# A change to a kernel

A Trainium2 kernel in Tile for eight cores. Each change is traced through the code before it is run; then its result is given, and at the end why.

## The inputs

From the reference program:

~~~python
kernel_name = 'mk_seq_postln_d1_jaxref_r8_44db34'
~~~

The reference program's inputs, by name, type and shape, before any split over the cores:

~~~text
L0_attn_hidden_states: bfloat16 [2, 1024, 512]
L0_attn_up_w: bfloat16 [128, 512]
L0_attn_gate_w: bfloat16 [128, 512]
L0_attn_local_point: bfloat16 [128]
L0_attn_local_approx_output: bfloat16 [512, 128]
L0_attn_fuse_weight: bfloat16 [512, 128, 6]
L0_attn_discount_factor: bfloat16 [6]
L0_attn_ffn_gate_w: bfloat16 [1248, 512]
L0_attn_ffn_up_w: bfloat16 [1248, 512]
L0_attn_ffn_down_w: bfloat16 [512, 1248]
L0_ffn_c1_w: bfloat16 [16, 512]
L0_ffn_c2_w: bfloat16 [1792, 16]
L0_ffn_w1: bfloat16 [1792, 512]
L0_ffn_w2t: bfloat16 [1792, 512]
~~~

## The kernel

This version passes the check below.

~~~python
import concourse.bass as bass
from concourse import mybir
from concourse.masks import make_identity
from concourse.replica_groups import get_dma_mask_from_physical, logical_to_physical_core_id
from concourse.libnrt import PhysicalAddress
BF = mybir.dt.bfloat16
F32 = mybir.dt.float32
ACT = mybir.ActivationFunctionType
OP = mybir.AluOpType
AX = mybir.AxisListType
def input_shard_spec():
    return {"L0_attn_hidden_states": (None, ("core_a", "core_b", "hbm"), None)}
def kernel(tc, ins, outs):
    nc = tc.nc
    out = outs[0]
    H, S, F, G, I = 512, 128, 1248, 6, 1792
    hs = ins["L0_attn_hidden_states"]
    gw, uw, lp = ins["L0_attn_gate_w"], ins["L0_attn_up_w"], ins["L0_attn_local_point"]
    lao, fuse, disc = ins["L0_attn_local_approx_output"], ins["L0_attn_fuse_weight"], ins["L0_attn_discount_factor"]
    fg, fu, fd = ins["L0_attn_ffn_gate_w"], ins["L0_attn_ffn_up_w"], ins["L0_attn_ffn_down_w"]
    c1, c2, w1, w2 = ins["L0_ffn_c1_w"], ins["L0_ffn_c2_w"], ins["L0_ffn_w1"], ins["L0_ffn_w2t"]
    with (
        tc.sbuf_pool(name="const", bufs=1) as cp,
        tc.sbuf_pool(name="work", bufs=3) as wp,
        tc.sbuf_pool(name="small", bufs=4) as sp,
        tc.psum_pool(name="acc", bufs=2) as accp,
        tc.psum_pool(name="mm", bufs=4) as mmp,
        tc.psum_pool(name="tp", bufs=2) as tpp,
    ):
        xT = cp.tile([128, 4, 256], BF, name="xT")
        gwT = cp.tile([128, 4, S], BF, name="gwT")
        uwT = cp.tile([128, 4, S], BF, name="uwT")
        laoT = cp.tile([128, 1, H], BF, name="laoT")
        fgT = cp.tile([128, 4, F], BF, name="fgT")
        fuT = cp.tile([128, 4, F], BF, name="fuT")
        fdT = cp.tile([128, 10, H], BF, name="fdT")
        c1T = cp.tile([128, 4, 16], BF, name="c1T")
        w1T = cp.tile([128, 4, I], BF, name="w1T")
        w2n = cp.tile([128, 14, H], BF, name="w2n")
        fun = cp.tile([128, 4, S, G], BF, name="fun")
        c2n = cp.tile([128, 14, 16], BF, name="c2n")
        lpb = cp.tile([128, 1], BF, name="lpb")
        dcb = cp.tile([128, G], BF, name="dcb")
        T = nc.sync.dma_start_transpose
        T(out=xT[:], in_=hs[:, :, :].rearrange("b t h -> (b t) h"))
        T(out=fgT[:, :, 0:256], in_=fg[0:256, :])
        T(out=fuT[:, :, 0:256], in_=fu[0:256, :])
        T(out=gwT[:], in_=gw[:, :])
        T(out=uwT[:], in_=uw[:, :])
        nc.gpsimd.dma_start(out=lpb[:], in_=lp.rearrange("(p o) -> p o", o=1))
        nc.gpsimd.dma_start(out=dcb[:], in_=disc[:].unsqueeze(0).to_broadcast([128, G]))
        for f0, f1 in ((256, 640), (640, 1248)):
            T(out=fgT[:, :, f0:f1], in_=fg[f0:f1, :])
            T(out=fuT[:, :, f0:f1], in_=fu[f0:f1, :])
        nc.scalar.dma_start(out=fun[:], in_=fuse.rearrange("(j p) s g -> p j s g", p=128))
        nc.scalar.dma_start(out=c2n[:], in_=c2.rearrange("(j p) r -> p j r", p=128))
        T(out=laoT[:], in_=lao[:, :])
        T(out=fdT[:, 0:9, :], in_=fd[:, 0:1152])
        T(out=fdT[:, 9:10, :], in_=fd[:, 1120:1248])
        T(out=c1T[:], in_=c1[:, :])
        w2v = w2.rearrange("(j p) d -> p j d", p=128)
        for i0, i1 in ((0, 512), (512, 1024), (1024, 1792)):
            T(out=w1T[:, :, i0:i1], in_=w1[i0:i1, :])
        nc.sync.dma_start(out=w2n[:, 0:8, :], in_=w2v[:, 0:8, :])
        nc.sync.dma_start(out=w2n[:, 8:14, :], in_=w2v[:, 8:14, :])
        ident = cp.tile([128, 128], BF, name="ident")
        make_identity(nc, ident[:])
        e6 = cp.tile([128, G], F32, name="e6")
        nc.scalar.activation(out=e6[:], in_=dcb[:], func=ACT.Exp, scale=-1.0)
        nh = cp.tile([128, 1], F32, name="nh")
        nc.vector.memset(nh[:], -0.5)
        lpf = cp.tile([128, 1], F32, name="lpf")
        nc.vector.tensor_copy(out=lpf[:], in_=lpb[:])
        c2x = cp.tile([128, 14, 48], BF, name="c2x")
        nc.gpsimd.memset(c2x[:], 0.0)
        nc.vector.tensor_copy(out=c2x[:, :, 0:16], in_=c2n[:])
        nc.vector.tensor_copy(out=c2x[:, :, 32:48], in_=c2n[:])
        c1x = cp.tile([128, 4, 48], BF, name="c1x")
        nc.gpsimd.memset(c1x[:], 0.0)
        nc.vector.tensor_copy(out=c1x[:, :, 0:16], in_=c1T[:])
        nc.vector.tensor_copy(out=c1x[:, :, 32:48], in_=c1T[:])
        wz = cp.tile([128, 512], BF, name="wz")
        nc.vector.memset(wz[:], 0.0)
        pw = mmp.tile([128, 512], F32, name="pw", tag="mm")
        for _ in range(11):
            nc.tensor.matmul(pw[:], lhsT=wz[:, 0:128], rhs=wz[:], start=True, stop=True)
        tm = cp.tile([128, 7, 256], BF, name="tm")
        def s_path():
            ps = mmp.tile([128, 2, 256], F32, name="ps", tag="mm")
            for k in range(4):
                nc.tensor.matmul(ps[:, 0, :], lhsT=gwT[:, k, :], rhs=xT[:, k, :], start=(k == 0), stop=(k == 3))
            for k in range(4):
                nc.tensor.matmul(ps[:, 1, :], lhsT=uwT[:, k, :], rhs=xT[:, k, :], start=(k == 0), stop=(k == 3))
            d = cp.tile([128, 256], F32, name="d")
            nc.vector.tensor_scalar(out=d[:], in0=ps[:, 0, :], scalar1=lpf[:], scalar2=None, op0=OP.subtract)
            nc.scalar.copy(out=tm[:, 6, :], in_=ps[:, 1, :])
            d2 = cp.tile([128, 256], F32, name="d2")
            nc.vector.tensor_tensor(out=d2[:], in0=d[:], in1=d[:], op=OP.mult)
            dk = cp.tile([128, 256], F32, name="dk")
            nc.vector.scalar_tensor_tensor(out=dk[:], in0=d2[:], scalar=6.25, in1=d[:], op0=OP.is_le, op1=OP.mult)
            prev = None
            for m in range(G):
                q = cp.tile([128, 256], F32, name=f"q{m}")
                if m == 0:
                    nc.vector.tensor_tensor(out=q[:], in0=ps[:, 1, :], in1=d[:], op=OP.mult)
                else:
                    nc.vector.tensor_tensor(out=q[:], in0=prev[:], in1=(dk if m == 4 else d)[:], op=OP.mult)
                nc.scalar.activation(out=tm[:, m, :], in_=q[:], func=ACT.Copy, scale=e6[:, m:m + 1])
                prev = q
        act = cp.tile([128, 10, 256], BF, name="act")
        for f in range(10):
            f0 = f * 128 if f < 9 else 1120
            pf = mmp.tile([128, 2, 256], F32, name="pf", tag="mm")
            for k in range(4):
                nc.tensor.matmul(pf[:, 0, :], lhsT=fgT[:, k, f0:f0 + 128], rhs=xT[:, k, :], start=(k == 0), stop=(k == 3))
            for k in range(4):
                nc.tensor.matmul(pf[:, 1, :], lhsT=fuT[:, k, f0:f0 + 128], rhs=xT[:, k, :], start=(k == 0), stop=(k == 3))
            sg = wp.tile([128, 256], F32, name="sg")
            nc.scalar.activation(out=sg[:], in_=pf[:, 0, :], func=ACT.Silu)
            nc.vector.tensor_tensor(out=act[:, f, :], in0=sg[:], in1=pf[:, 1, :], op=OP.mult)
            if f == 9:
                nc.vector.memset(act[0:32, f, :], 0.0)
            if f == 1:
                s_path()
        fuT6 = cp.tile([128, G, H], BF, name="fuT6")
        for g in range(G):
            pt = tpp.tile([128, 512], BF, name="pt", tag="tp")
            for j in range(4):
                nc.tensor.transpose(pt[:, j * 128:(j + 1) * 128], fun[:, j, :, g], ident[:])
            if g % 2:
                nc.vector.tensor_copy(out=fuT6[:, g, :], in_=pt[:])
            else:
                nc.scalar.copy(out=fuT6[:, g, :], in_=pt[:])
        c2T = cp.tile([48, I], BF, name="c2T")
        for c in range(4):
            n = 4 if c < 3 else 2
            pt = tpp.tile([128, 512], BF, name="pt", tag="tp")
            for j in range(n):
                nc.tensor.transpose(pt[0:48, j * 128:(j + 1) * 128], c2x[:, c * 4 + j, :], ident[:])
            nc.scalar.copy(out=c2T[:, c * 512:c * 512 + n * 128], in_=pt[0:48, 0:n * 128])
        accs = []
        for t in range(2):
            acc = accp.tile([128, 512], F32, name="acc", tag="acc")
            accs.append(acc)
            tok = slice(t * 128, (t + 1) * 128)
            nc.tensor.matmul(acc[:], lhsT=tm[:, 6, tok], rhs=laoT[:, 0, :], start=True, stop=False)
            for k in range(4):
                nc.tensor.matmul(acc[:, k * 128:(k + 1) * 128], lhsT=xT[:, k, tok], rhs=ident[:], start=False, stop=False)
            for m in range(G):
                nc.tensor.matmul(acc[:], lhsT=tm[:, m, tok], rhs=fuT6[:, m, :], start=False, stop=False)
            for f in range(10):
                nc.tensor.matmul(acc[:], lhsT=act[:, f, tok], rhs=fdT[:, f, :], start=False, stop=(f == 9))
        def layernorm(acc, dst):
            st = sp.tile([128, 6], F32, name="st")
            nc.vector.bn_stats(out=st[:], in_=acc[:])
            mv = sp.tile([128, 2], F32, name="mv")
            nc.vector.bn_aggr(out=mv[:], in_=st[:])
            rs = sp.tile([128, 1], F32, name="rs")
            ve = sp.tile([128, 1], F32, name="ve")
            nc.vector.tensor_scalar(out=ve[:], in0=mv[:, 1:2], scalar1=1e-5, scalar2=None, op0=OP.add)
            nc.gpsimd.tensor_tensor(out=rs[:], in0=ve[:], in1=nh[:], op=OP.pow)
            nc.vector.tensor_scalar(out=dst, in0=acc[:], scalar1=mv[:, 0:1], scalar2=rs[:], op0=OP.subtract, op1=OP.mult)
        ys = cp.tile([128, 2, H], BF, name="ys")
        zs, xlTs = [], []
        for t in range(2):
            xl = wp.tile([128, H], BF, name="xl")
            layernorm(accs[t], xl[:])
            pt = tpp.tile([128, 512], BF, name="pt", tag="tp")
            for k in range(4):
                nc.tensor.transpose(pt[:, k * 128:(k + 1) * 128], xl[:, k * 128:(k + 1) * 128], ident[:])
            xlT = wp.tile([128, 4, 128], BF, name="xlT")
            nc.scalar.copy(out=xlT[:], in_=pt[:])
            pz = mmp.tile([128, 512], F32, name="pz", tag="mm")
            for k in range(4):
                nc.tensor.matmul(pz[0:48, 0:128], lhsT=c1x[:, k, :], rhs=xlT[:, k, :], start=(k == 0), stop=(k == 3))
            z = wp.tile([48, 128], BF, name="z")
            nc.vector.tensor_copy(out=z[:], in_=pz[0:48, 0:128])
            nc.vector.tensor_tensor(out=z[32:48, :], in0=pz[32:48, 0:128], in1=z[32:48, :], op=OP.subtract)
            zs.append(z)
            xlTs.append(xlT)
        for t in range(2):
            z, xlT = zs[t], xlTs[t]
            acc = accp.tile([128, 512], F32, name="acc", tag="acc")
            hm = cp.tile([128, I], BF, name=f"hm{t}")
            if t == 0:
                hm0 = hm
            hmT = wp.tile([128, 14, 128], BF, name="hmT")
            for c in range(4):
                n = 512 if c < 3 else 256
                cs = slice(c * 512, c * 512 + n)
                pi = mmp.tile([128, 512], F32, name="pi", tag="mm")
                nc.tensor.matmul(pi[:, 0:n], lhsT=z[:], rhs=c2T[:, cs], start=True, stop=True)
                ph = mmp.tile([128, 512], F32, name="ph", tag="mm")
                for k in range(4):
                    nc.tensor.matmul(ph[:, 0:n], lhsT=xlT[:, k, :], rhs=w1T[:, k, cs], start=(k == 0), stop=(k == 3))
                bm = sp.tile([128, 16], F32, name="bm")
                piv = pi[:, 0:n].rearrange("p (b i) -> p b i", i=32)
                nc.vector.tensor_reduce(out=bm[:, 0:n // 32], in_=piv, axis=AX.X, op=OP.max)
                mk = wp.tile([128, 512], BF, name="mk")
                nc.vector.tensor_tensor(out=mk[:, 0:n].rearrange("p (b i) -> p b i", i=32), in0=piv,
                                        in1=bm[:, 0:n // 32].unsqueeze(2).to_broadcast([128, n // 32, 32]), op=OP.is_ge)
                hr = wp.tile([128, 512], BF, name="hr")
                nc.scalar.activation(out=hr[:, 0:n], in_=ph[:, 0:n], func=ACT.Relu)
                nc.vector.tensor_tensor(out=hm[:, cs], in0=hr[:, 0:n], in1=mk[:, 0:n], op=OP.mult)
                pt = tpp.tile([128, 512], BF, name="pt", tag="tp")
                for j in range(n // 128):
                    nc.tensor.transpose(pt[:, j * 128:(j + 1) * 128], hm[:, c * 512 + j * 128:c * 512 + (j + 1) * 128], ident[:])
                nc.scalar.copy(out=hmT[:, c * 4:c * 4 + n // 128, :].rearrange("p j t -> p (j t)"), in_=pt[:, 0:n])
                for j in range(n // 128):
                    jj = c * 4 + j
                    nc.tensor.matmul(acc[:], lhsT=hmT[:, jj, :], rhs=w2n[:, jj, :], start=(jj == 0), stop=(jj == 13))
                if c == 0:
                    for k in range(4):
                        nc.tensor.matmul(acc[:, k * 128:(k + 1) * 128], lhsT=xlT[:, k, :], rhs=ident[:], start=False, stop=False)
            layernorm(acc, ys[:, t, :])
        every = [cp.tile([128, 8, H], BF, name=f"every{t}") for t in range(2)]
        for t in range(2):
            nc.vector.tensor_copy(out=every[t][:, 0, 0:1], in_=hm0[:, 0:1])
        with tc.collective(replica_groups=[list(range(8))], shared_outs=[e[:] for e in every], sems=2) as cc:
            for t in range(2):
                ov = out[t, :, :].rearrange("(r p) d -> p r d", p=128)
                for arm in tc.SwitchCoreId([mybir.EngineType.Pool, mybir.EngineType.SP], n=128):
                    rank = arm.logical % 8
                    base = arm.logical - rank
                    dst = logical_to_physical_core_id(base)
                    masks = [get_dma_mask_from_physical(logical_to_physical_core_id(base + r), dst) for r in range(1, 8)]
                    if rank == 0:
                        nc.sync.dma_start(out=ov[:, 0, :], in_=ys[:, t, :])
                        if t == 0:
                            cc.wait_entry_barrier(synchronizes=[every[t][:]])
                        cc.wait_inc(cc.sems[t], sum(m.bit_count() for m in masks), acquire=[every[t][:]])
                        nc.sync.dma_start(out=ov[:, 1:8, :], in_=every[t][:, 1:8, :])
                    else:
                        pa = PhysicalAddress.from_phys(dst, node_id=arm.node_id_4)
                        assert pa.rid == arm.pa.rid
                        cc.remote_dma(every[t][:, rank, :], ys[:, t, :], remote_sem=cc.sems[t], pid=pa.pnc,
                                      routing_id=pa.rid, dma_engine_mask=masks[rank - 1])
~~~

## The check

Each version is built for the chip and then run in the instruction-level simulator with its race detector on. The run must end, and the outputs must be finite and agree with the reference within bounds. A version can fail by a data race, a semaphore race, a deadlock, NaN or inf, wrong values, a read of memory that it has not written, or a refusal by the build. The simulator fills memory that was never written with NaN and refuses most reads of bytes that still belong to an earlier tile. Tile gives a tile its slot at its first write; tiles of one tag take their slots in the order in which the code first writes them, while other ready work may be reordered; a deadlock over slots is found when the kernel is built.

## Change 1, to the kernel above

~~~diff
--- before.py
+++ after.py
@@ -8,12 +8,15 @@
 ACT = mybir.ActivationFunctionType
 OP = mybir.AluOpType
 AX = mybir.AxisListType
+ENG = mybir.EngineType
 def input_shard_spec():
     return {"L0_attn_hidden_states": (None, ("core_a", "core_b", "hbm"), None)}
 def kernel(tc, ins, outs):
     nc = tc.nc
     out = outs[0]
     H, S, F, G, I = 512, 128, 1248, 6, 1792
+    NB = 14
+    CH = NB * 32
     hs = ins["L0_attn_hidden_states"]
     gw, uw, lp = ins["L0_attn_gate_w"], ins["L0_attn_up_w"], ins["L0_attn_local_point"]
     lao, fuse, disc = ins["L0_attn_local_approx_output"], ins["L0_attn_fuse_weight"], ins["L0_attn_discount_factor"]
@@ -26,204 +29,228 @@
         tc.psum_pool(name="acc", bufs=2) as accp,
         tc.psum_pool(name="mm", bufs=4) as mmp,
         tc.psum_pool(name="tp", bufs=2) as tpp,
+        tc.manual_schedule(engines={ENG.PE, ENG.SP}),
     ):
-        xT = cp.tile([128, 4, 256], BF, name="xT")
-        gwT = cp.tile([128, 4, S], BF, name="gwT")
-        uwT = cp.tile([128, 4, S], BF, name="uwT")
-        laoT = cp.tile([128, 1, H], BF, name="laoT")
-        fgT = cp.tile([128, 4, F], BF, name="fgT")
-        fuT = cp.tile([128, 4, F], BF, name="fuT")
-        fdT = cp.tile([128, 10, H], BF, name="fdT")
-        c1T = cp.tile([128, 4, 16], BF, name="c1T")
-        w1T = cp.tile([128, 4, I], BF, name="w1T")
-        w2n = cp.tile([128, 14, H], BF, name="w2n")
-        fun = cp.tile([128, 4, S, G], BF, name="fun")
-        c2n = cp.tile([128, 14, 16], BF, name="c2n")
-        lpb = cp.tile([128, 1], BF, name="lpb")
-        dcb = cp.tile([128, G], BF, name="dcb")
+        def ct(shape, name, dt=BF):
+            return cp.tile(shape, dt, name=name)
+        xT = ct([128, 4, 256], "xT")
+        gwn, uwn = ct([128, H], "gwn"), ct([128, H], "uwn")
+        gwT, uwT = ct([128, 4, S], "gwT"), ct([128, 4, S], "uwT")
+        laon, laoT = ct([128, 4, S], "laon"), ct([128, H], "laoT")
+        fgT, fuT = ct([128, 4, F], "fgT"), ct([128, 4, F], "fuT")
+        fdT, fdn = ct([128, 10, H], "fdT"), ct([128, 4, 96], "fdn")
+        c1n, c1T = ct([16, H], "c1n"), ct([128, 4, 16], "c1T")
+        c2n, c2x, c2T = ct([32, 56 * 16], "c2n"), ct([32, 56, 32], "c2x"), ct([32, I], "c2T")
+        w1T, w2n = ct([128, 4, I], "w1T"), ct([128, 14, H], "w2n")
+        fun, fuT6 = ct([128, 4, S, G], "fun"), ct([128, G, H], "fuT6")
+        lpb, dcb = ct([128, 1], "lpb"), ct([128, G], "dcb")
+        ident, wz = ct([128, 128], "ident"), ct([128, 512], "wz")
         T = nc.sync.dma_start_transpose
+        nc.vector.memset(wz[:], 0.0)
         T(out=xT[:], in_=hs[:, :, :].rearrange("b t h -> (b t) h"))
-        T(out=fgT[:, :, 0:256], in_=fg[0:256, :])
-        T(out=fuT[:, :, 0:256], in_=fu[0:256, :])
-        T(out=gwT[:], in_=gw[:, :])
-        T(out=uwT[:], in_=uw[:, :])
+        nc.scalar.dma_start(out=gwn[:], in_=gw[:, :])
+        nc.scalar.dma_start(out=uwn[:], in_=uw[:, :])
         nc.gpsimd.dma_start(out=lpb[:], in_=lp.rearrange("(p o) -> p o", o=1))
         nc.gpsimd.dma_start(out=dcb[:], in_=disc[:].unsqueeze(0).to_broadcast([128, G]))
-        for f0, f1 in ((256, 640), (640, 1248)):
+        make_identity(nc, ident[:])
+        for f0, f1 in ((0, 256), (256, 768), (768, 1248)):
             T(out=fgT[:, :, f0:f1], in_=fg[f0:f1, :])
             T(out=fuT[:, :, f0:f1], in_=fu[f0:f1, :])
-        nc.scalar.dma_start(out=fun[:], in_=fuse.rearrange("(j p) s g -> p j s g", p=128))
-        nc.scalar.dma_start(out=c2n[:], in_=c2.rearrange("(j p) r -> p j r", p=128))
-        T(out=laoT[:], in_=lao[:, :])
+            if f0 == 256:
+                nc.sync.dma_start(out=fun[:], in_=fuse.rearrange("(j p) s g -> p j s g", p=128))
+        nc.sync.dma_start(out=laon[:], in_=lao.rearrange("(j p) s -> p j s", p=128))
+        nc.sync.dma_start(out=fdn[:], in_=fd[:, 1152:1248].rearrange("(j p) f -> p j f", p=128))
         T(out=fdT[:, 0:9, :], in_=fd[:, 0:1152])
-        T(out=fdT[:, 9:10, :], in_=fd[:, 1120:1248])
-        T(out=c1T[:], in_=c1[:, :])
+        nc.sync.dma_start(out=c1n[:], in_=c1[:, :])
+        nc.sync.dma_start(out=c2n[:], in_=c2.rearrange("(p j) r -> p (j r)", p=32))
         w2v = w2.rearrange("(j p) d -> p j d", p=128)
-        for i0, i1 in ((0, 512), (512, 1024), (1024, 1792)):
-            T(out=w1T[:, :, i0:i1], in_=w1[i0:i1, :])
+        T(out=w1T[:, :, 0:896], in_=w1[0:896, :])
+        T(out=w1T[:, :, 896:1792], in_=w1[896:1792, :])
         nc.sync.dma_start(out=w2n[:, 0:8, :], in_=w2v[:, 0:8, :])
         nc.sync.dma_start(out=w2n[:, 8:14, :], in_=w2v[:, 8:14, :])
-        ident = cp.tile([128, 128], BF, name="ident")
-        make_identity(nc, ident[:])
-        e6 = cp.tile([128, G], F32, name="e6")
-        nc.scalar.activation(out=e6[:], in_=dcb[:], func=ACT.Exp, scale=-1.0)
-        nh = cp.tile([128, 1], F32, name="nh")
-        nc.vector.memset(nh[:], -0.5)
-        lpf = cp.tile([128, 1], F32, name="lpf")
+        base, nd, e6 = ct([128, G], "base", F32), ct([128, G], "nd", F32), ct([128, G], "e6", F32)
+        nc.gpsimd.memset(base[:], 2.718281828459045)
+        nc.gpsimd.tensor_scalar(out=nd[:], in0=dcb[:], scalar1=-1.0, scalar2=None, op0=OP.mult)
+        nc.gpsimd.tensor_tensor(out=e6[:], in0=base[:], in1=nd[:], op=OP.pow)
+        lpf, eps = ct([128, 1], "lpf", F32), ct([128, 1], "eps", F32)
         nc.vector.tensor_copy(out=lpf[:], in_=lpb[:])
-        c2x = cp.tile([128, 14, 48], BF, name="c2x")
+        nc.vector.memset(eps[:], 1e-5)
         nc.gpsimd.memset(c2x[:], 0.0)
-        nc.vector.tensor_copy(out=c2x[:, :, 0:16], in_=c2n[:])
-        nc.vector.tensor_copy(out=c2x[:, :, 32:48], in_=c2n[:])
-        c1x = cp.tile([128, 4, 48], BF, name="c1x")
-        nc.gpsimd.memset(c1x[:], 0.0)
-        nc.vector.tensor_copy(out=c1x[:, :, 0:16], in_=c1T[:])
-        nc.vector.tensor_copy(out=c1x[:, :, 32:48], in_=c1T[:])
-        wz = cp.tile([128, 512], BF, name="wz")
-        nc.vector.memset(wz[:], 0.0)
-        pw = mmp.tile([128, 512], F32, name="pw", tag="mm")
-        for _ in range(11):
-            nc.tensor.matmul(pw[:], lhsT=wz[:, 0:128], rhs=wz[:], start=True, stop=True)
-        tm = cp.tile([128, 7, 256], BF, name="tm")
-        def s_path():
-            ps = mmp.tile([128, 2, 256], F32, name="ps", tag="mm")
-            for k in range(4):
-                nc.tensor.matmul(ps[:, 0, :], lhsT=gwT[:, k, :], rhs=xT[:, k, :], start=(k == 0), stop=(k == 3))
-            for k in range(4):
-                nc.tensor.matmul(ps[:, 1, :], lhsT=uwT[:, k, :], rhs=xT[:, k, :], start=(k == 0), stop=(k == 3))
-            d = cp.tile([128, 256], F32, name="d")
-            nc.vector.tensor_scalar(out=d[:], in0=ps[:, 0, :], scalar1=lpf[:], scalar2=None, op0=OP.subtract)
-            nc.scalar.copy(out=tm[:, 6, :], in_=ps[:, 1, :])
-            d2 = cp.tile([128, 256], F32, name="d2")
+        def mm(o, l, r, start=True, stop=True):
+            nc.tensor.matmul(o, lhsT=l, rhs=r, start=start, stop=stop)
+        def ptile():
+            return tpp.tile([128, 512], BF, name="pt", tag="tp")
+        def mtile(name):
+            return mmp.tile([128, 512], F32, name=name, tag="mm")
+        def transpose4(dst, src, np_, w, eng):
+            pt = ptile()
+            for j in range(4):
+                nc.tensor.transpose(pt[0:w, j * np_:(j + 1) * np_], src(j), ident[0:np_, 0:np_])
+            eng(out=dst, in_=pt[0:w, 0:4 * np_])
+        vcopy, acopy = nc.vector.tensor_copy, nc.scalar.copy
+        pw = mtile("pw")
+        for _ in range(7):
+            mm(pw[:], wz[:, 0:128], wz[:])
+        transpose4(gwT[:].rearrange("p j s -> p (j s)"), lambda j: gwn[:, j * 128:(j + 1) * 128], 128, 128, vcopy)
+        transpose4(uwT[:].rearrange("p j s -> p (j s)"), lambda j: uwn[:, j * 128:(j + 1) * 128], 128, 128, vcopy)
+        tm = ct([128, 7, 256], "tm")
+        ps = mmp.tile([128, 2, 256], F32, name="ps", tag="mm")
+        for i, w in enumerate((gwT, uwT)):
+            for k in range(4):
+                mm(ps[:, i, :], w[:, k, :], xT[:, k, :], k == 0, k == 3)
+        d, d2, dk = ct([128, 256], "d", F32), ct([128, 256], "d2", F32), ct([128, 256], "dk", F32)
+        nc.vector.tensor_scalar(out=d[:], in0=ps[:, 0, :], scalar1=lpf[:], scalar2=None, op0=OP.subtract)
+        prev = ct([128, 256], "q0", F32)
+        nc.vector.tensor_tensor(out=prev[:], in0=ps[:, 1, :], in1=d[:], op=OP.mult)
+        acopy(out=tm[:, 6, :], in_=ps[:, 1, :])
+        def powers():
+            q = prev
             nc.vector.tensor_tensor(out=d2[:], in0=d[:], in1=d[:], op=OP.mult)
-            dk = cp.tile([128, 256], F32, name="dk")
             nc.vector.scalar_tensor_tensor(out=dk[:], in0=d2[:], scalar=6.25, in1=d[:], op0=OP.is_le, op1=OP.mult)
-            prev = None
             for m in range(G):
-                q = cp.tile([128, 256], F32, name=f"q{m}")
-                if m == 0:
-                    nc.vector.tensor_tensor(out=q[:], in0=ps[:, 1, :], in1=d[:], op=OP.mult)
-                else:
-                    nc.vector.tensor_tensor(out=q[:], in0=prev[:], in1=(dk if m == 4 else d)[:], op=OP.mult)
+                if m:
+                    qn = ct([128, 256], f"q{m}", F32)
+                    nc.vector.tensor_tensor(out=qn[:], in0=q[:], in1=(dk if m == 4 else d)[:], op=OP.mult)
+                    q = qn
                 nc.scalar.activation(out=tm[:, m, :], in_=q[:], func=ACT.Copy, scale=e6[:, m:m + 1])
-                prev = q
-        act = cp.tile([128, 10, 256], BF, name="act")
-        for f in range(10):
-            f0 = f * 128 if f < 9 else 1120
+        act = ct([128, 10, 256], "act")
+        def ffn_up(f):
+            n = 128 if f < 9 else 96
             pf = mmp.tile([128, 2, 256], F32, name="pf", tag="mm")
-            for k in range(4):
-                nc.tensor.matmul(pf[:, 0, :], lhsT=fgT[:, k, f0:f0 + 128], rhs=xT[:, k, :], start=(k == 0), stop=(k == 3))
-            for k in range(4):
-                nc.tensor.matmul(pf[:, 1, :], lhsT=fuT[:, k, f0:f0 + 128], rhs=xT[:, k, :], start=(k == 0), stop=(k == 3))
+            for i, w in enumerate((fgT, fuT)):
+                for k in range(4):
+                    mm(pf[0:n, i, :], w[:, k, f * 128:f * 128 + n], xT[:, k, :], k == 0, k == 3)
             sg = wp.tile([128, 256], F32, name="sg")
-            nc.scalar.activation(out=sg[:], in_=pf[:, 0, :], func=ACT.Silu)
-            nc.vector.tensor_tensor(out=act[:, f, :], in0=sg[:], in1=pf[:, 1, :], op=OP.mult)
-            if f == 9:
-                nc.vector.memset(act[0:32, f, :], 0.0)
+            nc.scalar.activation(out=sg[0:n], in_=pf[0:n, 0, :], func=ACT.Silu)
+            nc.vector.tensor_tensor(out=act[0:n, f, :], in0=sg[0:n], in1=pf[0:n, 1, :], op=OP.mult)
+        def fuse_t(g):
+            transpose4(fuT6[:, g, :], lambda j: fun[:, j, :, g], 128, 128, acopy if g % 2 else vcopy)
+        for f in range(6):
+            ffn_up(f)
             if f == 1:
-                s_path()
-        fuT6 = cp.tile([128, G, H], BF, name="fuT6")
-        for g in range(G):
-            pt = tpp.tile([128, 512], BF, name="pt", tag="tp")
-            for j in range(4):
-                nc.tensor.transpose(pt[:, j * 128:(j + 1) * 128], fun[:, j, :, g], ident[:])
-            if g % 2:
-                nc.vector.tensor_copy(out=fuT6[:, g, :], in_=pt[:])
-            else:
-                nc.scalar.copy(out=fuT6[:, g, :], in_=pt[:])
-        c2T = cp.tile([48, I], BF, name="c2T")
+                powers()
+        for f in range(6, 10):
+            fuse_t(f - 6)
+            ffn_up(f)
+        fuse_t(4)
+        fuse_t(5)
+        transpose4(laoT[:], lambda j: laon[:, j, :], 128, 128, vcopy)
+        transpose4(fdT[0:96, 9, :], lambda j: fdn[:, j, :], 128, 96, vcopy)
+        accs = [accp.tile([128, 512], F32, name="acc", tag="acc") for _ in range(2)]
+        def s_part(t):
+            acc, tok = accs[t], slice(t * 128, (t + 1) * 128)
+            mm(acc[:], tm[:, 6, tok], laoT[:], True, False)
+            for k in range(4):
+                mm(acc[:, k * 128:(k + 1) * 128], xT[:, k, tok], ident[:], False, False)
+            for m in range(G):
+                mm(acc[:], tm[:, m, tok], fuT6[:, m, :], False, False)
+        def down(t, f0, f1):
+            acc, tok = accs[t], slice(t * 128, (t + 1) * 128)
+            for f in range(f0, f1):
+                n = 128 if f < 9 else 96
+                mm(acc[:], act[0:n, f, tok], fdT[0:n, f, :], False, f == 9)
+        def layernorm(acc, dst):
+            st, mv = sp.tile([128, 6], F32, name="st"), sp.tile([128, 2], F32, name="mv")
+            nc.vector.bn_stats(out=st[:], in_=acc[:])
+            nc.vector.bn_aggr(out=mv[:], in_=st[:])
+            sd, rs = sp.tile([128, 1], F32, name="sd"), sp.tile([128, 1], F32, name="rs")
+            nc.scalar.activation(out=sd[:], in_=mv[:, 1:2], func=ACT.Sqrt, bias=eps[:])
+            nc.vector.reciprocal(out=rs[:], in_=sd[:])
+            nc.vector.tensor_scalar(out=dst, in0=acc[:], scalar1=mv[:, 0:1], scalar2=rs[:], op0=OP.subtract, op1=OP.mult)
+        xls = [ct([128, H], f"xl{t}") for t in range(2)]
+        xlTs = [ct([128, 4, 128], f"xlT{t}") for t in range(2)]
+        zs = [ct([16, 128], f"z{t}") for t in range(2)]
+        def xl_t(t):
+            transpose4(xlTs[t][:].rearrange("p k t -> p (k t)"), lambda k: xls[t][:, k * 128:(k + 1) * 128], 128, 128, acopy)
+        def zmm(t):
+            pz = mtile("pz")
+            for k in range(4):
+                mm(pz[0:16, 0:128], c1T[:, k, :], xlTs[t][:, k, :], k == 0, k == 3)
+            acopy(out=zs[t][:], in_=pz[0:16, 0:128])
+        hms = [ct([128, I], f"hm{t}") for t in range(2)]
+        hmTs = [ct([128, 14, 128], f"hmT{t}") for t in range(2)]
+        def up2(t, c):
+            z, xlT, hm = zs[t], xlTs[t], hms[t]
+            cs = slice(c * CH, (c + 1) * CH)
+            pi, ph = mtile("pi"), mtile("ph")
+            mm(pi[:, 0:CH], z[:], c2T[0:16, cs])
+            for k in range(4):
+                mm(ph[:, 0:CH], xlT[:, k, :], w1T[:, k, cs], k == 0, k == 3)
+            bm = sp.tile([128, NB], F32, name="bm")
+            piv = pi[:, 0:CH].rearrange("p (b i) -> p b i", i=32)
+            nc.vector.tensor_reduce(out=bm[:], in_=piv, axis=AX.X, op=OP.max)
+            mk, hr = wp.tile([128, CH], BF, name="mk"), wp.tile([128, CH], BF, name="hr")
+            nc.vector.tensor_tensor(out=mk[:].rearrange("p (b i) -> p b i", i=32), in0=piv,
+                                    in1=bm[:].unsqueeze(2).to_broadcast([128, NB, 32]), op=OP.is_ge)
+            nc.scalar.activation(out=hr[:], in_=ph[:, 0:CH], func=ACT.Relu)
+            nc.vector.tensor_tensor(out=hm[:, cs], in0=hr[:], in1=mk[:], op=OP.mult)
+        accs2 = []
+        def hm_t(t, j0, j1):
+            pt = ptile()
+            for j in range(j0, j1):
+                nc.tensor.transpose(pt[:, (j - j0) * 128:(j - j0 + 1) * 128], hms[t][:, j * 128:(j + 1) * 128], ident[:])
+            acopy(out=hmTs[t][:, j0:j1, :].rearrange("p j t -> p (j t)"), in_=pt[:, 0:(j1 - j0) * 128])
+        def down2(t, j0, j1):
+            acc = accs2[t]
+            for j in range(j0, j1):
+                mm(acc[:], hmTs[t][:, j, :], w2n[:, j, :], j == 0, j == 13)
+                if j == 0:
+                    for k in range(4):
+                        mm(acc[:, k * 128:(k + 1) * 128], xlTs[t][:, k, :], ident[:], False, False)
+        s_part(0)
+        down(0, 0, 10)
+        layernorm(accs[0], xls[0][:])
+        s_part(1)
+        transpose4(c1T[:].rearrange("p j r -> p (j r)"), lambda j: c1n[:, j * 128:(j + 1) * 128], 16, 128, vcopy)
+        nc.vector.tensor_copy(out=c2x[:, :, 0:16], in_=c2n[:].rearrange("p (j r) -> p j r", r=16))
+        nc.vector.transpose(out=c2T[:].rearrange("r (p j) -> r j p", p=32), in_=c2x[:])
+        down(1, 0, 5)
+        xl_t(0)
+        down(1, 5, 9)
+        zmm(0)
+        down(1, 9, 10)
+        layernorm(accs[1], xls[1][:])
         for c in range(4):
-            n = 4 if c < 3 else 2
-            pt = tpp.tile([128, 512], BF, name="pt", tag="tp")
-            for j in range(n):
-                nc.tensor.transpose(pt[0:48, j * 128:(j + 1) * 128], c2x[:, c * 4 + j, :], ident[:])
-            nc.scalar.copy(out=c2T[:, c * 512:c * 512 + n * 128], in_=pt[0:48, 0:n * 128])
-        accs = []
+            up2(0, c)
+            if c == 2:
+                xl_t(1)
+            if c == 3:
+                zmm(1)
+        accs2.append(accp.tile([128, 512], F32, name="acc2", tag="acc"))
+        for c in range(4):
+            up2(1, c)
+        SEG = ((0, 3), (3, 7), (7, 10), (10, 14))
+        hm_t(0, *SEG[0])
+        hm_t(0, *SEG[1])
+        down2(0, *SEG[0])
+        hm_t(0, *SEG[2])
+        down2(0, *SEG[1])
+        hm_t(0, *SEG[3])
+        down2(0, *SEG[2])
+        hm_t(1, *SEG[0])
+        down2(0, *SEG[3])
+        ys = ct([128, 2, H], "ys")
+        layernorm(accs2[0], ys[:, 0, :])
+        accs2.append(accp.tile([128, 512], F32, name="acc2", tag="acc"))
+        hm_t(1, *SEG[1])
+        down2(1, *SEG[0])
+        hm_t(1, *SEG[2])
+        down2(1, *SEG[1])
+        hm_t(1, *SEG[3])
+        down2(1, *SEG[2])
+        down2(1, *SEG[3])
+        layernorm(accs2[1], ys[:, 1, :])
+        every = [ct([128, 8, H], f"every{t}") for t in range(2)]
         for t in range(2):
-            acc = accp.tile([128, 512], F32, name="acc", tag="acc")
-            accs.append(acc)
-            tok = slice(t * 128, (t + 1) * 128)
-            nc.tensor.matmul(acc[:], lhsT=tm[:, 6, tok], rhs=laoT[:, 0, :], start=True, stop=False)
-            for k in range(4):
-                nc.tensor.matmul(acc[:, k * 128:(k + 1) * 128], lhsT=xT[:, k, tok], rhs=ident[:], start=False, stop=False)
-            for m in range(G):
-                nc.tensor.matmul(acc[:], lhsT=tm[:, m, tok], rhs=fuT6[:, m, :], start=False, stop=False)
-            for f in range(10):
-                nc.tensor.matmul(acc[:], lhsT=act[:, f, tok], rhs=fdT[:, f, :], start=False, stop=(f == 9))
-        def layernorm(acc, dst):
-            st = sp.tile([128, 6], F32, name="st")
-            nc.vector.bn_stats(out=st[:], in_=acc[:])
-            mv = sp.tile([128, 2], F32, name="mv")
-            nc.vector.bn_aggr(out=mv[:], in_=st[:])
-            rs = sp.tile([128, 1], F32, name="rs")
-            ve = sp.tile([128, 1], F32, name="ve")
-            nc.vector.tensor_scalar(out=ve[:], in0=mv[:, 1:2], scalar1=1e-5, scalar2=None, op0=OP.add)
-            nc.gpsimd.tensor_tensor(out=rs[:], in0=ve[:], in1=nh[:], op=OP.pow)
-            nc.vector.tensor_scalar(out=dst, in0=acc[:], scalar1=mv[:, 0:1], scalar2=rs[:], op0=OP.subtract, op1=OP.mult)
-        ys = cp.tile([128, 2, H], BF, name="ys")
-        zs, xlTs = [], []
-        for t in range(2):
-            xl = wp.tile([128, H], BF, name="xl")
-            layernorm(accs[t], xl[:])
-            pt = tpp.tile([128, 512], BF, name="pt", tag="tp")
-            for k in range(4):
-                nc.tensor.transpose(pt[:, k * 128:(k + 1) * 128], xl[:, k * 128:(k + 1) * 128], ident[:])
-            xlT = wp.tile([128, 4, 128], BF, name="xlT")
-            nc.scalar.copy(out=xlT[:], in_=pt[:])
-            pz = mmp.tile([128, 512], F32, name="pz", tag="mm")
-            for k in range(4):
-                nc.tensor.matmul(pz[0:48, 0:128], lhsT=c1x[:, k, :], rhs=xlT[:, k, :], start=(k == 0), stop=(k == 3))
-            z = wp.tile([48, 128], BF, name="z")
-            nc.vector.tensor_copy(out=z[:], in_=pz[0:48, 0:128])
-            nc.vector.tensor_tensor(out=z[32:48, :], in0=pz[32:48, 0:128], in1=z[32:48, :], op=OP.subtract)
-            zs.append(z)
-            xlTs.append(xlT)
-        for t in range(2):
-            z, xlT = zs[t], xlTs[t]
-            acc = accp.tile([128, 512], F32, name="acc", tag="acc")
-            hm = cp.tile([128, I], BF, name=f"hm{t}")
-            if t == 0:
-                hm0 = hm
-            hmT = wp.tile([128, 14, 128], BF, name="hmT")
-            for c in range(4):
-                n = 512 if c < 3 else 256
-                cs = slice(c * 512, c * 512 + n)
-                pi = mmp.tile([128, 512], F32, name="pi", tag="mm")
-                nc.tensor.matmul(pi[:, 0:n], lhsT=z[:], rhs=c2T[:, cs], start=True, stop=True)
-                ph = mmp.tile([128, 512], F32, name="ph", tag="mm")
-                for k in range(4):
-                    nc.tensor.matmul(ph[:, 0:n], lhsT=xlT[:, k, :], rhs=w1T[:, k, cs], start=(k == 0), stop=(k == 3))
-                bm = sp.tile([128, 16], F32, name="bm")
-                piv = pi[:, 0:n].rearrange("p (b i) -> p b i", i=32)
-                nc.vector.tensor_reduce(out=bm[:, 0:n // 32], in_=piv, axis=AX.X, op=OP.max)
-                mk = wp.tile([128, 512], BF, name="mk")
-                nc.vector.tensor_tensor(out=mk[:, 0:n].rearrange("p (b i) -> p b i", i=32), in0=piv,
-                                        in1=bm[:, 0:n // 32].unsqueeze(2).to_broadcast([128, n // 32, 32]), op=OP.is_ge)
-                hr = wp.tile([128, 512], BF, name="hr")
-                nc.scalar.activation(out=hr[:, 0:n], in_=ph[:, 0:n], func=ACT.Relu)
-                nc.vector.tensor_tensor(out=hm[:, cs], in0=hr[:, 0:n], in1=mk[:, 0:n], op=OP.mult)
-                pt = tpp.tile([128, 512], BF, name="pt", tag="tp")
-                for j in range(n // 128):
-                    nc.tensor.transpose(pt[:, j * 128:(j + 1) * 128], hm[:, c * 512 + j * 128:c * 512 + (j + 1) * 128], ident[:])
-                nc.scalar.copy(out=hmT[:, c * 4:c * 4 + n // 128, :].rearrange("p j t -> p (j t)"), in_=pt[:, 0:n])
-                for j in range(n // 128):
-                    jj = c * 4 + j
-                    nc.tensor.matmul(acc[:], lhsT=hmT[:, jj, :], rhs=w2n[:, jj, :], start=(jj == 0), stop=(jj == 13))
-                if c == 0:
-                    for k in range(4):
-                        nc.tensor.matmul(acc[:, k * 128:(k + 1) * 128], lhsT=xlT[:, k, :], rhs=ident[:], start=False, stop=False)
-            layernorm(acc, ys[:, t, :])
-        every = [cp.tile([128, 8, H], BF, name=f"every{t}") for t in range(2)]
-        for t in range(2):
-            nc.vector.tensor_copy(out=every[t][:, 0, 0:1], in_=hm0[:, 0:1])
+            nc.vector.tensor_copy(out=every[t][:, 0, 0:1], in_=hms[0][:, 0:1])
         with tc.collective(replica_groups=[list(range(8))], shared_outs=[e[:] for e in every], sems=2) as cc:
             for t in range(2):
                 ov = out[t, :, :].rearrange("(r p) d -> p r d", p=128)
-                for arm in tc.SwitchCoreId([mybir.EngineType.Pool, mybir.EngineType.SP], n=128):
+                for arm in tc.SwitchCoreId([ENG.Pool, ENG.SP], n=128):
                     rank = arm.logical % 8
-                    base = arm.logical - rank
-                    dst = logical_to_physical_core_id(base)
-                    masks = [get_dma_mask_from_physical(logical_to_physical_core_id(base + r), dst) for r in range(1, 8)]
+                    first = arm.logical - rank
+                    dst = logical_to_physical_core_id(first)
+                    masks = [get_dma_mask_from_physical(logical_to_physical_core_id(first + r), dst) for r in range(1, 8)]
                     if rank == 0:
                         nc.sync.dma_start(out=ov[:, 0, :], in_=ys[:, t, :])
                         if t == 0:
~~~

### Trace

1. Hunks in order.
 - Header: alias `ENG`; constants `NB = 14`, `CH = 448`.
 - Pools: unchanged, plus `tc.manual_schedule(engines={ENG.PE, ENG.SP})`.
 - Loads: `gwn`, `uwn`, `laon`, `fdn`, `c1n`, `c2n` arrive by plain DMA and are transposed on chip. `fgT`/`fuT` and `w1T` are cut differently. `fun` moves to the sync queue.
 - Scalars: `e6` comes from GpSimd `pow`; `nh` goes, `eps` arrives.
 - `c2x`, `c2T`: 32-wide, with a VectorE transpose. The 48-row high/low split of `z` goes.
 - FFN tail: 96 rows instead of an overlapped, zeroed 128.
 - Layernorm: ScalarE `Sqrt` and VectorE `reciprocal`.
 - Second FFN: four chunks of 448, transposes in segments 3, 4, 3, 4, PE order by hand.
 - Tail: `hm0` becomes `hms[0]`; `base` becomes `first`.

2. Weight transposes. `transpose4` writes `pt[0:w, j * np_:(j + 1) * np_]`. For `gwn` at j = 0, 1, 3 the columns are 0:128, 128:256 and 384:512, so `gwT[p, j, s] = gw[s, 128j+p]`, which the removed DMA transpose gave. For `laon`, `laon[p, j, s] = lao[128j+p, s]`, so `pt[s, 128j+p]` is `lao` transposed. For `c1n`, np_ = 16 with `ident[0:16, 0:16]`: columns 0:16 through 48:64, and 64 elements copied into `c1T`. The Trainium skill (PSUM) warns that a 2-byte transpose writes slots in pairs; every run here is unit-step, even and starts on a 4-byte boundary, so each element lands at its own address.

3. FFN tail. `T(out=fdT[:, 0:9, :], ...)` fills f = 0..8. Are the unwritten partitions 96..127 of `fdT[:, 9, :]` or `act[:, 9, :]` read? `fdn` gives `fdT[0:96, 9, :]`. `ffn_up(9)` uses columns 1152:1248 and writes `pf[0:96]`, `sg[0:96]` and `act[0:96, 9, :]`. `down` reads with `n = 128 if f < 9 else 96`, so no NaN byte enters. The cuts 0:256, 256:768, 768:1248 tile F exactly, each a multiple of 16; 0:896 and 896:1792 tile I.

4. Gate transpose. `c2.rearrange("(p j) r -> p (j r)", p=32)` puts `c2[56p+j, r]` at `c2n[p, 16j+r]`. `c2x[p, j, 0:16]` takes it, and the GpSimd memset has zeroed r = 16..31. The transpose works on 32×32 blocks: block j gives out[r, j, p] = `c2x[p, j, r]`, and the output view `"r (p j) -> r j p"` places that at `c2T[r, 56p+j]`. Trips: j = 0, p = 1 is column 56, row 56 of `c2`; j = 55, p = 31 is column 1791. The layout is right. Is a strided block output legal? The Trainium skill says VectorE transposes in SBUF in 32×32 blocks and states no ban on an output stride. Element starts stay 2-byte aligned and both sides have 32 partitions and 1792 elements. Builder acceptance is a residual risk that the printed lines do not settle.

5. `z` precision. The old code formed a bf16 `z` and its residue in rows 32:48; now only `acopy(out=zs[t][:], in_=pz[0:16, 0:128])` remains. Does the block mask flip? Rounding each of 16 terms by up to 2^-9 relative gives a logit error near 0.1 % of the logit spread. The mean gap between the top two of 32 is some tenths of that spread, so roughly a few blocks in a thousand may change winner. The passing kernel already rounds `xl` to bf16 before the `c1` product, an error of the same relative order that also moves `z`, and its result is accepted. The bound itself is not printed. The loss is real but similar in size to an accepted one; it stays as the main numeric risk.

6. `e6`. `base` is e in fp32, `nd = -dcb`, and `pow` gives exp(-disc). The chain stays on GpSimd in SBUF, with each core reading its own partitions; `dcb` is a tracked DMA destination. `base` is later needed by nobody as an integer, because the core code uses `first`. Closed.

7. Layernorm. `Sqrt` reads `mv[:, 1:2]` with `bias=eps[:]`, which `nc.vector.memset(eps[:], 1e-5)` writes. That is sqrt(var + eps), then the reciprocal, the same as power -0.5. The Trainium skill (ScalarE) gives measured `Sqrt` error of at most 58 ULP over [1,2), far below bf16 output rounding, and advises exactly this split of reciprocal and square root. The table load is placed by the compiler.

8. Accumulation bits. In `ps` and `pf` the second half's first matmul has start set after the first half finished its four, so clearing the bank's bits costs the first half nothing. In `accs`, `mm(acc[:], tm[:, 6, tok], laoT[:], True, False)` covers all 512 columns first; the 128-column identity matmuls then add. `down2` does the same at j = 0. The two `acc` tiles lie in separate banks.

9. Chunks. c = 0, 1, 3 give columns 0:448, 448:896, 1344:1792; 448 fp32 is 1792 bytes, inside one bank, and 14 blocks of 32. K = 16 on both sides: `z[:]` and `c2T[0:16, cs]`. Segment widths are at most 4×128 = 512 columns of `pt`. `hm_t(0, 3, 7)` reads `hm` columns 384:896, spanning chunks 0 and 1, both written by then.

10. PE order fixed by hand: can it wait on something behind it? `xl_t(0)` needs `layernorm(accs[0])`, after `down(0, 0, 10)`, which is earlier. `zmm(0)` needs `c1T`, transposed earlier. `xl_t(1)`, after `up2(0, 2)`, needs `down(1, 9, 10)`, earlier. `zmm(1)` precedes `up2(1, 0)`. `hm_t(1, 0, 3)` follows all `up2(1, *)`. No backward wait.

11. Slots. `acc` has 2: `accs[0]`, `accs[1]`, then `accs2[0]`, first written at `down2(0, 0, 3)`, after `layernorm(accs[0])` has all its inputs. `accs2[1]` is first written at `down2(1, 0, 3)`, needing the slot of `accs[1]`, whose last reader feeds `xl_t(1)`, earlier on PE. `mm` has 4: each `up2` takes two, freed by VectorE and ScalarE ops whose inputs come from that same or an earlier PE step. `tp` has 2, each freed by one copy. `hr` and `mk` have 3, freed by the mask multiply. No cycle. Banks: 2 + 4 + 2 = 8, as before.

12. SP order. The sync DMAs at the top wait on no compute. Tail stores follow them, and every core's peers write only to rank 0. All DMA transposes remain on one queue, so the skill's two-stream corruption does not arise; plain loads on the scalar queue beside them are allowed. The printed part of the collective keeps its order; the rest of it is left out of the diff as unchanged.

13. Names and reads. `every[t][:, 0, 0:1]` reads `hms[0][:, 0:1]`, written by `up2(0, 0)`. `powers()` reads `prev` into a local `q`, so no unbound name. `act`, `tm` and `fuT6` are fully written before `s_part`. Added SBUF tiles are a few KiB per partition each, against a total far below the limit.

14. Weighing. No certain fault was met. Possible ones, in order met: the builder refusing the strided VectorE transpose, then mask flips from the dropped `z` residue. The riskiest new access is `c2T`, closed by `out=c2T[:].rearrange("r (p j) -> r j p", p=32)`, which matches the load's `(p j)`. The forecast is a pass.

Verdict before the run: it passes the check (chance of passing: 80 in 100).

### Result

The version passed the check.

## Why change 1 passed

A near version read memory that it had not written, or went out of bounds:

~~~text
concourse.bass_interp.WorkerFailure: Worker process crashed during simulation: 1 (exit code 1), 2 (exit code 1), 3 (exit code 1), 4 (exit code 1), 5 (exit code 1), 6 (exit code 1), 7 (exit code 1), 8 (exit code 1)
Worker 1 raised RuntimeError: Attempt to read data for sbuf tensor fdT_123 (id: 15) accessed memory that's uninitialized
(The other workers' errors are in this exception's `raised`, and on stderr.)
~~~

From that version to this one:

~~~diff
--- before.py
+++ after.py
@@ -136,4 +136,5 @@
         fuse_t(5)
         transpose4(laoT[:], lambda j: laon[:, j, :], 128, 128, vcopy)
+        transpose4(fdT[0:96, 9, :], lambda j: fdn[:, j, :], 128, 96, vcopy)
         accs = [accp.tile([128, 512], F32, name="acc", tag="acc") for _ in range(2)]
         def s_part(t):
~~~

The place where this version could most easily have broken is slice 9 of `fdT`. The old kernel filled it by `T(out=fdT[:, 9:10, :], in_=fd[:, 1120:1248])`. The change removes that line and keeps only `T(out=fdT[:, 0:9, :], in_=fd[:, 0:1152])`, which writes slices 0 to 8. The last 96 columns now arrive in `fdn` and reach slice 9 only through `transpose4(fdT[0:96, 9, :], lambda j: fdn[:, j, :], 128, 96, vcopy)`.

That line is the whole difference from the near version. Without it `down(0, 0, 10)` at f = 9 still reads `fdT[0:n, f, :]` with n = 96, and no instruction has written those bytes. The message fits: it names `fdT_123` and memory "that's uninitialized". It names no instruction, but the matmul in `down` is the only code that reads `fdT`, and only its step f = 9 had no writer.

The added line writes partitions 0 to 95, all 512 columns, before the first `down` in the code. The readers use the same n, so partitions 96 to 127 of slice 9, unwritten in both `fdT` and `act`, are never touched. The rule comes from the check and the message: every byte that a matmul reads must have been written.

The trace in hindsight. Step 3 decided it: it names the writer of slice 9 and matches its 96 rows to the reads.

Step 5, "up to 2^-9 relative": bf16 keeps 8 significant bits, so rounding reaches 2^-8. Its flip rate and comparison with `xl` are estimates.

Step 7, "advises exactly this split": the ScalarE page puts the reciprocal first and `Sqrt` second; the code does the reverse.

Step 13, "`act`, `tm` and `fuT6` are fully written": `act[96:128, 9, :]` is never written, and step 3's n keeps it unread. "a few KiB per partition each": `gwn` is 1024 bytes and `fdn` 768. "far below the limit" was not added up.

The pass settles step 4's builder doubt and, for this check's inputs, the dropped `z` residue.

To carry over. When the transposing load of a tail is replaced by a plain load plus an on-chip transpose, check that each slice of the destination still has a writer, and that the partition count of that write covers the count every reader uses.
